# A change to a kernel

A Trainium2 kernel in Tile. Each change is traced through the code before it is run; then its result is given, and at the end why.

## The inputs

From the reference program:

~~~python
kernel_name = 'mk_perceiver_d1_seqx_r2_97bf9a'
~~~

The reference program's inputs, by name, type and shape:

~~~text
x: float32 [4, 128, 512]
ctx_1024: float32 [4, 2048, 512]
fside_BxS2_0: float32 [4, 2048]
mask_BxS2_bk0: bool [4, 2048]
L0_xattn_Wq_w: float32 [512, 512]
L0_xattn_Wq_b: float32 [512]
L0_xattn_Wkv_w: float32 [1024, 512]
L0_xattn_Wkv_b: float32 [1024]
L0_xattn_out_w: float32 [512, 512]
L0_xattn_out_b: float32 [512]
L0_attn_Wq: float32 [512, 512]
L0_attn_bq: float32 [512]
L0_attn_Wk: float32 [512, 512]
L0_attn_bk: float32 [512]
L0_attn_Wv: float32 [512, 512]
L0_attn_bv: float32 [512]
L0_attn_Wo: float32 [512, 512]
L0_attn_bo: float32 [512]
L0_ffn_gate_w: float32 [512, 8]
L0_ffn_w1: float32 [8, 512, 2048]
L0_ffn_w2: float32 [8, 2048, 512]
~~~

## The kernel

This version passes the check below. Parts that the changes do not touch are left out, as marked.

~~~python
import math
from contextlib import ExitStack
import concourse.bass as bass
import concourse.tile as tile
from concourse import mybir
from concourse._compat import with_exitstack
from concourse.masks import make_identity
F32 = mybir.dt.float32
BF16 = mybir.dt.bfloat16
I32 = mybir.dt.int32
U8 = mybir.dt.uint8
AF = mybir.ActivationFunctionType
ALU = mybir.AluOpType
AX = mybir.AxisListType
PSUM = bass.MemoryType.PSUM
P = 128
B, S, D = 4, 128, 512
SK = 2048
H, DH = 16, 32
NE, FF = 8, 2048
CAP = 32
C = D // P
KB = SK // 512
NB = SK // P
CAPS = (1, 2, 4, 4)
BASE = (0, 1, 3, 7)
GROUPS = ((0, 3), (3, 4), (7, 4))
NS = sum(CAPS)
BANKS = ("s0", "s1", "s2", "s3", "mm", "t0", "t1", "av")
LN_EPS = 1e-5
LO, HI = 1e-7, 1.0 - 1e-7
SCALE = DH**-0.5
MASKED = -3.0e38
FLOOR = -1.0e38
class Place:
    def __init__(self, tags, make, name=""):
        self.tags, self.make, self.name = tags, make, name
        self.users = 0
        self.tag = self.tile = None
        self.end = 0.0
class Step:
    def __init__(self, engines, emit, after, places):
        self.engines, self.emit, self.places = engines, emit, places
        self.after = [s for s in after if s is not None]
        self.then, self.rank, self.end, self.start = [], 0.0, None, None
        self.engine = None
        for s in self.after:
            s.then.append(self)
        for p in places:
            p.users += 1
class Plan:
    NEAR = 0.3
    HOP = 0.08
    def __init__(self, tags):
        self.free = {tag: [0.0] * n for tag, n in tags.items()}
        self.steps = []
        self.stage = None
        self.first = {}
    def step(self, engines, emit, after=(), places=()):
        s = Step(engines, emit, after, list(places))
        s.stage = self.stage
        self.steps.append(s)
        return s
    def wait(self, time, after=()):
        return self.step({None: time}, lambda e: None, after)
# ... lines 66 to 72 left out
        left = {s: len(s.after) for s in self.steps}
# ... lines 74 to 112 left out
    def emit(self, order):
        for s in order:
            for p in s.places:
                if p.tile is None:
                    p.tile = p.make(p.tag)
            s.emit(s.engine)
# ... lines 119 to 146 left out
):
    nc = tc.nc
    const = ctx.enter_context(tc.tile_pool(name="const", bufs=1))
    small = ctx.enter_context(tc.tile_pool(name="small", bufs=2))
    dram = ctx.enter_context(tc.tile_pool(name="dram", bufs=1, space=bass.MemoryType.DRAM))
    wpool = ctx.enter_context(tc.tile_pool(name="wpool", bufs=7))
    moe = ctx.enter_context(tc.tile_pool(name="moe", bufs=1))
    psum_pool = tc.tile_pool(name="psum", bufs=1, space=PSUM)
    psum = psum_pool.__enter__()
    def weight(src, name, after=None):
        t = wpool.tile([P, C, D], F32, tag="w", name=name)
        load = nc.sync.dma_start(out=t, in_=src.rearrange("(c p) o -> p c o", p=P))
        if after is not None:
            landed = mybir.DependencyInfo(mybir.DependencyClass.Sync, mybir.DependencyReason.SCHED_ONLY)
            tc.add_manual_dep(load.ins, after.ins.name, landed, reason="transfers in order")
        return t
    def columns(src, name):
        t = const.tile([P, C], F32, name=name)
        nc.scalar.dma_start(out=t, in_=src)
        return t
    def rows(src, name, tag=None):
        t = const.tile([P, D], F32, tag=tag or name, name=name)
        nc.scalar.dma_start(out=t, in_=src.partition_broadcast(P))
        return t
    turns = ["t0", "t1"]
    def bank(tag, name, shape=None):
        if tag == "tr":
            turns.append(turns.pop(0))
            tag = turns[-1]
        return psum.tile(shape or [P, 512], F32, tag=tag, name=name, bufs=1)
    nblk = B * NB
    mask_sb = const.tile([nblk, P], U8, name="mask_sb")
    side_sb = const.tile([nblk, P], F32, name="side_sb")
    nc.scalar.dma_start(out=mask_sb, in_=mask.rearrange("b (j k) -> (b j) k", k=P))
    nc.scalar.dma_start(out=side_sb, in_=side.rearrange("b (j k) -> (b j) k", k=P))
    x_in = wpool.tile([P, B, D], F32, tag="w", name="x_in")
# ... lines 183 to 185 left out
    w_kv = moe.tile([P, 2, C, D], F32, tag="wide", name="w_kv", bufs=1)
# ... lines 187 to 189 left out
    pre_pool = tc.tile_pool(name="pre", bufs=1)
    pre = pre_pool.__enter__()
    def layer_norm(dst, src, name, pool=True):
        stats = small.tile([P, nc.vector.BN_STATS_DIM], F32, tag="stats", name=f"st_{name}")
        nc.vector.bn_stats(stats, src)
        mv = small.tile([P, nc.vector.BN_AGGR_DIM], F32, tag="mv", name=f"mv_{name}")
        nc.vector.bn_aggr(mv, stats)
        rstd = small.tile([P, 1], F32, tag="rstd", name=f"rs_{name}")
# ... lines 198 to 205 left out
        )
    def transpose_rows(dst, src, name, copy=nc.vector.tensor_copy):
        pt = bank("tr", f"tp_{name}", [P, C, P])
        for c in range(C):
            nc.tensor.transpose(pt[:, c, :], src[:, c * P : (c + 1) * P], ident)
        copy(dst, pt)
    def project(lhs, rhs, name, tag="mm"):
        ps = bank(tag, f"ps_{name}", [P, D])
        for c in range(C):
            nc.tensor.matmul(ps, lhsT=lhs(c), rhs=rhs(c), start=(c == 0), stop=(c == C - 1))
        return ps
    def normalized(att_t, av, total, c, name):
        inv0 = small.tile([P, 4], F32, tag="inv0", name=f"inv0_{name}")
        nc.vector.reciprocal(inv0, total)
        inv = small.tile([P, 4, DH], F32, tag="inv", name=f"inv_{name}")
        nc.vector.tensor_copy(inv, inv0.unsqueeze(2).to_broadcast([P, 4, DH]))
        nc.tensor.matmul(
            av[:, 1, :], lhsT=inv.rearrange("p r d -> p (r d)"), rhs=ident, start=True, stop=True
        )
        inv_t = small.tile([P, S], F32, tag="inv_t", name=f"inv_t_{name}")
        nc.scalar.copy(inv_t, av[:, 1, :])
        nc.vector.tensor_mul(att_t[:, c, :], av[:, 0, :], inv_t)
    in_order = tc.manual_schedule(
        engines={mybir.EngineType.PE, mybir.EngineType.DVE, mybir.EngineType.Activation}
    )
    in_order.__enter__()
    zeros = pre.tile([nblk, P], F32, name="zeros")
    nc.vector.memset(zeros, 0.0)
    pad = pre.tile([nblk + 1, P], F32, name="pad")
    nc.vector.memset(pad, MASKED)
    ones = const.tile([P, P], F32, name="ones")
    nc.gpsimd.memset(ones, 1.0)
    def steps(name, n, row, per_row, per_col, value=1.0):
        t = pre.tile([nblk, B, n], F32, name=name)
        nc.gpsimd.affine_select(
            out=t, in_=ones[:nblk, : B * n].rearrange("p (b t) -> p b t", b=B),
            compare_op=ALU.is_ge, fill=0.0, base=row, pattern=[[per_col, B], [0, n]], channel_multiplier=per_row,
        )
        return t
    same = steps("same", NB, 0, 1, -NB)
    nc.gpsimd.affine_select(
        out=same, in_=same,
        compare_op=ALU.is_ge, fill=0.0, base=NB - 1, pattern=[[NB, B], [0, NB]], channel_multiplier=-1,
    )
    before = pre.tile([nblk, B, NB], F32, name="before")
    nc.gpsimd.affine_select(
        out=before, in_=same,
        compare_op=ALU.is_ge, fill=0.0, base=-1, pattern=[[NB, B], [1, NB]], channel_multiplier=-1,
    )
    from_b = pre.tile([nblk, B - 1], F32, name="from_b")
    nc.gpsimd.affine_select(
        out=from_b, in_=ones[:nblk, : B - 1],
        compare_op=ALU.is_ge, fill=0.0, base=-NB, pattern=[[-NB, B - 1]], channel_multiplier=1,
    )
    batch = pre.tile([nblk, 1], F32, name="batch")
    nc.vector.tensor_reduce(batch, from_b, AX.X, ALU.add)
    scratch_i = pre.tile([P, 8, P], I32, name="scratch_i")
    nc.gpsimd.iota(scratch_i[:nblk, 0, :B], pattern=[[1, B]], base=0, channel_multiplier=0)
    for p in range(B):
        nc.gpsimd.iota(
            scratch_i[:nblk, 1, BASE[p] : BASE[p] + CAPS[p]], pattern=[[1, CAPS[p]]], base=16 * p + 1, channel_multiplier=0
        )
    each = pre.tile([nblk, B], F32, name="each")
    nc.vector.tensor_copy(each, scratch_i[:nblk, 0, :B])
    codes = pre.tile([nblk, NS], F32, name="codes")
    nc.vector.tensor_copy(codes, scratch_i[:nblk, 1, :NS])
    nc.gpsimd.iota(scratch_i[:nblk, 2, :], pattern=[[0, P]], base=0, channel_multiplier=P)
    first = pre.tile([nblk, P], F32, name="first")
    nc.vector.tensor_copy(first, scratch_i[:nblk, 2, :])
    nc.gpsimd.iota(scratch_i[:, 3, :2], pattern=[[nblk, 2]], base=-nblk, channel_multiplier=1)
    past = const.tile([P, 2], F32, name="past")
    nc.vector.tensor_copy(past, scratch_i[:, 3, :2])
    part = past[:, 1:2]
    order = pre.tile([nblk, B], F32, name="order")
    nc.vector.tensor_scalar(order, each, batch, None, op0=ALU.subtract)
    first_x = pre.tile([nblk, P], F32, name="first_x")
    nc.vector.tensor_scalar(first_x, ones[:nblk, :], batch, P / NB, op0=ALU.mult, op1=ALU.mult)
    batch16 = pre.tile([nblk, 1], F32, name="batch16")
    nc.vector.tensor_scalar_mul(batch16, batch, 1.0 / NB)
    own = pre.tile([nblk, B], F32, name="own")
    nc.vector.tensor_scalar(own, each, batch, float(B), op0=ALU.is_equal, op1=ALU.mult)
    nsame = pre.tile([nblk, nblk], F32, name="nsame")
    nc.vector.tensor_scalar_mul(nsame, same.rearrange("p b t -> p (b t)"), -float(B))
    keyb_dram = dram.tile([nblk + 1, P], F32, name="keyb_dram")
    nc.gpsimd.dma_start(out=keyb_dram[nblk : nblk + 1, :], in_=pad[nblk : nblk + 1, :])
    ident = const.tile([P, P], F32, name="ident")
    make_identity(nc, ident)
    nc.gpsimd.iota(scratch_i[:, 4, :CAP], pattern=[[1, CAP]], base=1, channel_multiplier=0)
    slot = const.tile([P, CAP], F32, name="slot")
    nc.vector.tensor_copy(slot, scratch_i[:, 4, :CAP])
    eps = const.tile([P, 1], F32, name="eps")
    nc.gpsimd.memset(eps, LN_EPS)
    power = const.tile([P, 1], F32, name="power")
    nc.gpsimd.memset(power, -0.5)
    xq_bc = columns(xq_b, "xq_bc")
    xk_bc = columns(xk_b, "xk_bc")
    xv_br = rows(xv_b, "xv_br")
    xo_br = rows(xo_b, "xo_br", tag="rows_o")
    xnt = wpool.tile([P, C, B * S], F32, tag="w", name="xnt")
    mv = pre.tile([P, B, 2], F32, name="x_mv")
    rstd = pre.tile([P, B, 1], F32, name="x_rstd")
    def statistics(b):
        stats = small.tile([P, nc.vector.BN_STATS_DIM], F32, tag="stats", name=f"st_x{b}")
        nc.vector.bn_stats(stats, x_in[:, b, :])
        nc.vector.bn_aggr(mv[:, b, :], stats)
    def normalize(b):
        xn = small.tile([P, D], F32, tag="xn", name=f"xn_{b}")
        nc.vector.tensor_scalar(xn, x_in[:, b, :], mv[:, b, 0:1], rstd[:, b, :], op0=ALU.subtract, op1=ALU.mult)
        return xn
    def turn(b, xn):
        transpose_rows(xnt[:, :, b * S : (b + 1) * S], xn, f"x{b}", nc.scalar.copy)
    statistics(0)
    statistics(1)
    statistics(2)
    mask_f = pre.tile([nblk, P], F32, name="mask_f")
    nc.vector.tensor_copy(mask_f, mask_sb)
    flag = pre.tile([nblk, 1], F32, name="flag")
# ... lines 323 to 333 left out
    more = pre.tile([nblk, B], F32, name="more")
    nc.vector.tensor_add(more, ps[:nblk, :B], order)
    fewer = pre.tile([nblk, B], F32, name="fewer")
    pos = pre.tile([nblk, 1], F32, name="pos")
    nc.vector.tensor_scalar(fewer, more, 0.0, None, op0=ALU.is_lt, op1=ALU.add, accum_out=pos)
    code = pre.tile([nblk, 1], F32, name="code")
    nc.vector.tensor_scalar(code, pos, 16.0, 1.0, op0=ALU.mult, op1=ALU.add)
    nc.vector.tensor_scalar(code, code, ps_rank[:nblk, :1], flag, op0=ALU.add, op1=ALU.mult)
    chosen = pre.tile([nblk, NS], F32, name="chosen")
    taken_n = pre.tile([nblk, 1], F32, name="taken_n")
    nc.vector.tensor_scalar(chosen, codes, code, None, op0=ALU.is_equal, op1=ALU.add, accum_out=taken_n)
    at = pre.tile([nblk, B], F32, name="at")
    nc.vector.tensor_scalar(at, each, pos, None, op0=ALU.is_equal)
    ps = bank("s2", "ps_block")
    nc.tensor.matmul(ps[:, :NS], lhsT=first, rhs=chosen, start=True, stop=True)
    nc.tensor.matmul(ps[:, NS : NS + B], lhsT=first_x, rhs=at, start=True, stop=True)
    nc.vector.reciprocal(rstd, rstd)
    xn0 = normalize(0)
    block = const.tile([P, NS + B], I32, name="block")
    nc.vector.tensor_scalar(block, ps[:, : NS + B], part, None, op0=ALU.add)
    ps = bank("s3", "ps_keyrow")
    nc.tensor.matmul(ps[:NS, :1], lhsT=chosen, rhs=past[:nblk, 0:1], start=True, stop=True)
    nc.tensor.matmul(
        ps[:1, 8 : 8 + B], lhsT=batch16, rhs=at, start=True, stop=True
    )
    keyrow = const.tile([NS, 1], I32, name="keyrow")
    nc.vector.tensor_scalar(keyrow, ps[:NS, :1], float(nblk), None, op0=ALU.add)
    perm = const.tile([1, B], I32, name="perm")
    nc.vector.tensor_copy(perm, ps[:1, 8 : 8 + B])
    beyond = pre.tile([nblk, 1], F32, name="beyond")
    nc.vector.tensor_sub(beyond, flag, taken_n)
# ... lines 365 to 370 left out
    over = const.tile([P, 1], I32, name="over")
    nc.vector.tensor_copy(over, ps[:, :1])
    fits = const.tile([P, 1], F32, name="fits")
# ... lines 374 to 380 left out
    xk_bs = const.tile([P, C], F32, name="xk_bs")
    nc.scalar.mul(xk_bs, xk_bc, SCALE)
    pre_pool.__exit__(None, None, None)
    def queries():
        qt = wpool.tile([P, C, B, S], F32, tag="w", name="qt")
        for c in range(C):
            ps = project(lambda i: w_q[:, i, c * P : (c + 1) * P], lambda i: xnt[:, i, :], f"q{c}", ("s0", "s1", "s2", "s3")[c])
            nc.scalar.activation(
                qt[:, c, :, :].rearrange("p b t -> p (b t)"), ps, AF.Identity, bias=xq_bc[:, c : c + 1]
            )
            nc.sync.dma_start(
                out=q_dram.rearrange("(b p) (c t) -> p b c t", p=P, t=S)[:, :, c, :], in_=qt[:, c, :, :]
            )
    cross_stack = ExitStack()
    cxs = []
    q_dram = dram.tile([B * P, C * S], F32, name="q_dram")
    xs = const.tile([P, B, D], F32, name="xs")
    keyc_sb = const.tile([NS, P], F32, name="keyc_sb")
    keyc_dram = dram.tile([NS, P], F32, name="keyc_dram")
    def fetch(out, src, idx):
        return nc.gpsimd.indirect_dma_start(
            out=out, out_offset=None, in_=src, in_offset=bass.IndirectOffsetOnAxis(ap=idx, axis=0)
        )
    def fetch_blocks(g):
        base, n = GROUPS[g]
        cxs.append(wpool.tile([P, n, C * P], F32, tag="w", name=f"cx_{g}"))
        for w in range(n):
            last = fetch(cxs[g][:, w, :], ctx_b, block[:, base + w : base + w + 1])
        return last
    fetch_blocks(0)
    home = [
        nc.values_load(
            perm[0:1, b : b + 1], engines=[mybir.EngineType.SP], min_val=0, max_val=B - 1,
            skip_runtime_bounds_check_because="one of the batches",
        )
        for b in range(B)
    ]
    for i in range(B):
        nc.sync.dma_start(out=xs[:, i, :], in_=x[bass.ds(home[i], 1), :, :].rearrange("o t d -> (o t) d"))
    longer = dram.tile([B * S, D], F32, name="longer")
    n_over = nc.values_load(
        over[0:1, 0:1], min_val=0, max_val=nblk, skip_runtime_bounds_check_because="a count of blocks"
    )
    with tc.If(n_over > 0):
        with tc.tile_pool(name="la", bufs=1, side="right") as la:
            w_o = weight(xo_w, "w_o_l")
            xn_t = la.tile([P, C, S], F32, tag="xn_t", name="lxn_t")
            for b in range(B):
                xb = la.tile([P, D], F32, tag="xb", name=f"lxb_{b}")
                nc.sync.dma_start(out=xb, in_=x[b])
                xn = small.tile([P, D], F32, tag="xn", name=f"lxn_{b}")
                layer_norm(xn, xb, f"l{b}", pool=False)
                xn_t = la.tile([P, C, S], F32, tag="xn_t", name=f"lxn_t_{b}")
                transpose_rows(xn_t, xn, f"l{b}")
                qb = la.tile([P, C, S], F32, tag="qb", name=f"lqb_{b}")
# ... lines 436 to 443 left out
                att_t = small.tile([P, C, S], F32, tag="att_t", name=f"latt_t_{b}")
                for c in range(C):
                    av = bank("av", f"lav_{b}_{c}", [P, 2, S])
                    total = small.tile([P, 4], F32, tag="total", name=f"ltotal_{b}_{c}")
                    cs = slice(c * P, (c + 1) * P)
                    kt = la.tile([P, SK], F32, tag="kt", name=f"lkt_{b}_{c}")
                    vs = la.tile([P, NB, P], F32, tag="vs", name=f"lvs_{b}_{c}")
                    for kb in range(KB):
                        cx = la.tile([P, 4, C * P], F32, tag="cx", name=f"lcx_{b}_{c}_{kb}")
                        j0 = (b * NB + kb * 4) * P
                        nc.sync.dma_start(
                            out=cx, in_=ctx_b[j0 : j0 + 4 * P, :].rearrange("(w p) f -> p w f", p=P)
                        )
# ... lines 457 to 471 left out
                    for r in range(4):
                        rr = slice(r * DH, (r + 1) * DH)
                        n = f"{b}_{c}_{r}"
                        sc = la.tile([P, SK], F32, tag="sc", name=f"lsc_{n}")
                        top = small.tile([P, KB], F32, tag="ltop", name=f"ltop_{n}")
                        for kb in range(KB):
# ... lines 478 to 482 left out
                            bias = la.tile([P, 512], F32, tag="bias", name=f"lbias_{n}_{kb}")
                            j0 = b * NB + kb * 4
                            nc.sync.dma_start(
                                out=bias,
                                in_=keyb_dram[j0 : j0 + 4, :].rearrange("j k -> (j k)").partition_broadcast(P),
                            )
                            nc.vector.tensor_tensor_reduce(
                                out=sc[:, kb * 512 : (kb + 1) * 512], in0=ps, in1=bias, scale=1.0,
                                scalar=FLOOR, op0=ALU.add, op1=ALU.max, accum_out=top[:, kb : kb + 1],
                            )
                        ntop = small.tile([P, 1], F32, tag="lntop", name=f"lntop_{n}")
                        nc.vector.tensor_reduce(ntop, top, AX.X, ALU.max, negate=True)
                        nc.scalar.activation(sc, sc, AF.Exp, bias=ntop, accum_out=total[:, r : r + 1])
                        for kb in range(KB):
# ... lines 497 to 500 left out
                            pt = la.tile([P, 4, P], F32, tag="pt", name=f"lpt_{n}_{kb}")
                            nc.vector.tensor_copy(pt, tp)
                            for i in range(4):
                                nc.tensor.matmul(
                                    av[rr, 0, :], lhsT=vs[:, 4 * kb + i, rr], rhs=pt[:, i, :],
                                    start=(kb == 0 and i == 0), stop=(kb == KB - 1 and i == 3),
                                )
                    normalized(att_t, av, total, c, f"l{b}_{c}")
                ps = project(lambda i: att_t[:, i, :], lambda i: w_o[:, i, :], f"lo{b}")
                res = la.tile([P, D], F32, tag="res", name=f"lres_{b}")
                nc.vector.tensor_copy(res, ps)
                nc.sync.dma_start(out=longer[b * S : (b + 1) * S, :], in_=res)
            for i in range(B):
                res = la.tile([P, D], F32, tag="res", name=f"lres2_{i}")
                fetch(res, longer, block[:, NS + i : NS + i + 1])
                nc.vector.tensor_add(xs[:, i, :], xs[:, i, :], res)
    xa = cross_stack.enter_context(tc.tile_pool(name="xa", bufs=2, side="right"))
    engines = {
        mybir.EngineType.PE, mybir.EngineType.DVE, mybir.EngineType.Activation, mybir.EngineType.Pool
    }
    planned = tc.manual_schedule(engines=engines)
    planned.__enter__()
    queries()
    fetch_blocks(1)
    fetch(keyc_sb, keyb_dram, keyrow)
    nc.gpsimd.dma_start(out=keyc_dram, in_=keyc_sb)
    qg = wpool.tile([P, B, C * S], F32, tag="w", name="qg")
    for i in range(B):
        fetch(qg[:, i, :], q_dram, block[:, NS + i : NS + i + 1])
        nc.gpsimd.tensor_add(xs[:, i, :], xs[:, i, :], xo_br)
    keyb = xa.tile([P, NS * P], F32, name="keyb", bufs=1)
    nc.sync.dma_start(out=keyb, in_=keyc_dram.rearrange("j k -> (j k)").partition_broadcast(P))
    last_blocks = fetch_blocks(2)
    w_o = weight(xo_w, "w_o", after=last_blocks)
    a_wq, a_wk, a_wv, a_wo = (
        weight(w, f"a_w{n}", after=last_blocks) for n, w in enumerate((aq_w, ak_w, av_w, ao_w))
    )
    tags = {t: 1 for t in BANKS}
    tags.update(wide=1)
    plan = Plan(tags)
    PE, DVE, ACT, POOL = "PE", "DVE", "ACT", "POOL"
    def psum_tile(allowed, name, shape):
        return Place(allowed, lambda tag: psum.tile(shape, F32, tag=tag, name=name, bufs=1), name)
    def sbuf_tile(pool, tag, bufs, shape, name):
        plan.free.setdefault(tag, [0.0] * bufs)
        return Place((tag,), lambda _: pool.tile(shape, F32, tag=tag, name=name, bufs=bufs), name)
    FILL = ("mm",)
    TURN = ("t0", "t1")
    SUMS = ("av",)
    ANY = ("mm", "s3", "s2", "s1", "s0", "av", "t1", "t0")
    latest = {}
    def products(n, cost, one, places, after=(), kind=None):
        last = None
        for k in range(n):
            last = plan.step(
                {PE: cost}, lambda e, k=k: one(k), list(after) + [latest.get(kind)] if k == 0 else [last], places
            )
            if k == 0 and kind:
                latest[kind] = last
        return last
    wide = Place(("wide",), lambda _: w_kv)
    come = [plan.wait(24.0), plan.wait(46.0), plan.wait(61.0)]
    queries_come = plan.wait(52.0)
    kts, vts, group_v = {}, {}, {}
    def keys(g):
# ... lines 566 to 568 left out
        for j in range(C):
            ps = psum_tile(FILL + (() if g == 2 else ("s0", "s1", "s2", "s3")), f"k{g}_{j}", [P, n, P])
            kt = sbuf_tile(xa, "kt", 8, [P, n, P], f"kt_{g}_{j}")
            def one(k, ps=ps, j=j):
                nc.tensor.matmul(
                    ps.tile, lhsT=w_k[:, k, j * P : (j + 1) * P], rhs=cx[:, :, k * P : (k + 1) * P],
                    start=(k == 0), stop=(k == C - 1),
                )
            def scaled(e, ps=ps, kt=kt, j=j):
                nc.scalar.activation(kt.tile, ps.tile, AF.Identity, bias=xk_bs[:, j : j + 1], scale=SCALE)
            last = products(C, 0.22 * n, one, [ps, kt], [come[g]], "kt")
            wide.users += 1
            last.places.append(wide)
# ... lines 582 to 584 left out
    def values(g):
# ... lines 586 to 588 left out
        for j in range(n):
            ps = psum_tile(FILL + (() if g == 2 else ("s0", "s1", "s2", "s3")), f"v{g}_{j}", [P, D])
            vt = sbuf_tile(xa, "vt", 8, [P, D], f"vt_{g}_{j}")
            def one(k, ps=ps, j=j):
                nc.tensor.matmul(
                    ps.tile, lhsT=cx[:, j, k * P : (k + 1) * P], rhs=w_v[:, k, :], start=(k == 0), stop=(k == C - 1)
                )
            def biased(e, ps=ps, vt=vt):
                nc.vector.tensor_add(vt.tile, ps.tile, xv_br)
            last = products(C, 0.87, one, [ps, vt], [come[g]], "vt")
            wide.users += 1
            last.places.append(wide)
# ... lines 601 to 605 left out
    def cross(i, st):
        plan.stage = f"cross{i}"
        n, base = CAPS[i], BASE[i]
        per, nk = C // n, n * P
# ... lines 610 to 617 left out
        def score(e, banks=banks, st=st):
            for g in range(per):
                c = st * per + g
                _, kt, w0 = kts[base, c]
                for r in range(4):
                    rr = slice(r * DH, (r + 1) * DH)
                    nc.tensor.matmul(
                        banks[r].tile[:, g, :], lhsT=qg[rr, i, c * S : (c + 1) * S],
                        rhs=kt.tile[rr, w0 : w0 + n, :].rearrange("p w k -> p (w k)"), start=True, stop=True,
                    )
# ... lines 628 to 633 left out
        for r in range(4):
            for g in range(per):
                def shift(e, r=r, g=g, banks=banks, sc=sc, top=top):
                    nc.vector.tensor_tensor_reduce(
                        out=sc[r].tile[:, g, :], in0=banks[r].tile[:, g, :], in1=keyb[:, base * P : (base + n) * P],
                        scale=1.0, scalar=FLOOR, op0=ALU.add, op1=ALU.max, accum_out=top.tile[:, r * per + g : r * per + g + 1],
                    )
                tops.append(plan.step({DVE: 0.08 + nk / 960}, shift, [scored], [banks[r], sc[r], top]))
        def negate(e, top=top, ntop=ntop):
            nc.vector.tensor_scalar_mul(ntop.tile[:, : 4 * per], top.tile[:, : 4 * per], -1.0)
# ... lines 644 to 647 left out
                def exponential(e, r=r, g=g, sc=sc, ntop=ntop, total=total):
                    nc.scalar.activation(
                        sc[r].tile[:, g, :], sc[r].tile[:, g, :], AF.Exp, bias=ntop.tile[:, r * per + g : r * per + g + 1],
                        accum_out=total.tile[:, g, r : r + 1],
                    )
                exps[r, g] = plan.step({ACT: 0.28 + nk / 1200}, exponential, [negated], [sc[r], ntop, total])
        for pair in [range(g, min(g + 2, per)) for g in range(0, per, 2)]:
            c0, m = st * per + pair[0], len(pair)
            inv = sbuf_tile(small, "inv", 2, [P, m, 4, DH], f"inv_{i}_{c0}")
            inv_t = sbuf_tile(small, "inv_t", 2, [P, m, S], f"inv_t_{i}_{c0}")
            ip = psum_tile(TURN, f"ip_{i}_{c0}", [P, m, S])
            av = psum_tile(SUMS, f"av_{i}_{c0}", [P, m, S])
            def invert(e, pair=pair, inv=inv, m=m, c0=c0):
                inv0 = small.tile([P, m, 4], F32, tag="inv0", name=f"inv0_{i}_{c0}")
                nc.vector.reciprocal(inv0, total.tile[:, pair[0] : pair[0] + m, :])
                nc.vector.tensor_copy(inv.tile, inv0.unsqueeze(3).to_broadcast([P, m, 4, DH]))
            def spread(e, inv=inv, ip=ip, m=m):
                for k in range(m):
                    nc.tensor.matmul(
                        ip.tile[:, k, :], lhsT=inv.tile[:, k, :, :].rearrange("p r d -> p (r d)"), rhs=ident,
                        start=True, stop=True,
                    )
            def take(e, inv_t=inv_t, ip=ip):
                (nc.vector.tensor_copy if e == DVE else nc.scalar.copy)(inv_t.tile, ip.tile)
            mine = [exps[r, g] for g in pair for r in range(4)]
            t = plan.step({DVE: 0.27 + 0.12 * m}, invert, mine, [inv, total])
            t = plan.step({PE: 0.05 + 0.25 * m}, spread, [t], [ip, inv, inv_t])
            taken = plan.step({ACT: 0.14 + 0.12 * m}, take, [t], [ip, inv_t])
            sums = []
            for g in pair:
                c = st * per + g
                for w in range(n):
                    tp = psum_tile(TURN, f"tp_{i}_{c}_{w}", [P, 4, P])
                    pt = sbuf_tile(xa, "pt", 3, [P, 4, P], f"pt_{i}_{c}_{w}")
                    def turn_over(e, g=g, w=w, tp=tp):
                        for r in range(4):
                            nc.tensor.transpose(tp.tile[:, r, :], sc[r].tile[:, g, w * P : (w + 1) * P], ident)
                    def copy(e, tp=tp, pt=pt):
                        (nc.vector.tensor_copy if e == DVE else nc.scalar.copy)(pt.tile, tp.tile)
                    made, vt = vts[base + w]
                    def add_up(e, w=w, c=c, k=g - pair[0], pt=pt, av=av, vt=vt):
                        for r in range(4):
                            h = 4 * c + r
                            nc.tensor.matmul(
                                av.tile[r * DH : (r + 1) * DH, k, :], lhsT=vt.tile[:, h * DH : (h + 1) * DH],
                                rhs=pt.tile[:, r, :], start=(w == 0), stop=(w == n - 1),
                            )
# ... lines 695 to 697 left out
                    )
                    copied = plan.step({ACT: 0.56, DVE: 0.68}, copy, [turned], [tp, pt])
                    sums.append(plan.step({PE: 0.38}, add_up, [copied, made] + sums[-1:], [pt, av, vt]))
            def divide(e, c0=c0, m=m, av=av, inv_t=inv_t):
                nc.vector.tensor_mul(att.tile[:, c0 : c0 + m, :], av.tile, inv_t.tile)
            parts_done[i].append(plan.step({DVE: 0.16 + 0.13 * m}, divide, [taken] + sums[-1:], [av, inv_t, att]))
    def cross_out(i, w_o_come):
        att = atts[i]
        ps = psum_tile(TURN + FILL, f"ps_o{i}", [P, D])
        def one(k):
            nc.tensor.matmul(ps.tile, lhsT=att.tile[:, k, :], rhs=w_o[:, k, :], start=(k == 0), stop=(k == C - 1))
        def gather(e):
            nc.vector.scalar_tensor_tensor(
                xs[:, i, :], ps.tile, fits[:, 0:1], xs[:, i, :], op0=ALU.mult, op1=ALU.add
            )
        last = products(C, 0.87, one, [ps], parts_done[i] + [w_o_come])
        att.users += 1
        last.places.append(att)
        crossed[i] = plan.step({DVE: 0.75}, gather, [last], [ps])
    sa = tc.tile_pool(name="sa", bufs=1)
# ... lines 718 to 722 left out
    gw = const.tile([P, C, NE], F32, name="gw")
    nc.scalar.dma_start(out=gw, in_=gate_w)
    aq_bs = const.tile([P, C], F32, name="aq_bs")
    nc.scalar.mul(aq_bs, aq_bc, SCALE)
    def normed(b, name, after):
# ... lines 728 to 730 left out
        def statistic(e):
            stats = small.tile([P, nc.vector.BN_STATS_DIM], F32, tag="stats", name=f"st_{name}{b}")
            nc.vector.bn_stats(stats, xs[:, b, :])
            nc.vector.bn_aggr(mv.tile, stats)
            nc.vector.tensor_scalar(rstd.tile, mv.tile[:, 1:2], LN_EPS, None, op0=ALU.add)
        def root(e):
            nc.gpsimd.tensor_tensor(rstd.tile, rstd.tile, power, ALU.pow)
        def norm(e):
            nc.vector.tensor_scalar(
                xn.tile, xs[:, b, :], mv.tile[:, 0:1], rstd.tile, op0=ALU.subtract, op1=ALU.mult
            )
        t = plan.step({DVE: 1.08}, statistic, [after], [mv, rstd])
# ... lines 743 to 746 left out
        def turn_over(e):
            for c in range(C):
                nc.tensor.transpose(tp.tile[:, c, :], xn.tile[:, c * P : (c + 1) * P], ident)
        def copy(e):
            nc.scalar.copy(xt.tile, tp.tile)
        t = plan.step({PE: 0.6}, turn_over, [done], [xn, tp, xt])
        return xn, done, xt, plan.step({ACT: 0.58}, copy, [t], [tp, xt])
    def self_attention(b, fill, come):
        plan.stage = f"self{b}"
# ... lines 756 to 759 left out
        def numbers(e):
            nc.vector.tensor_tensor(roof.tile, xt.tile[:, 0, :], xt.tile[:, 0, :], ALU.is_equal)
            nc.vector.tensor_scalar_mul(roof.tile, roof.tile, HI)
        def number(e):
            nc.vector.tensor_scalar(floor.tile, xn.tile[:, 0:1], xn.tile[:, 0:1], LO, op0=ALU.is_equal, op1=ALU.mult)
            nc.vector.tensor_scalar(ceil.tile, xn.tile[:, 0:1], xn.tile[:, 0:1], HI, op0=ALU.is_equal, op1=ALU.mult)
        numbered = plan.step({DVE: 0.5}, numbers, [xt_done], [xt, roof])
        floored = plan.step({DVE: 0.3}, number, [xn_done], [xn, floor, ceil])
        made = {}
        for what, w, at in (("q", a_wq, come[0]), ("k", a_wk, come[1])):
# ... lines 770 to 772 left out
            for c in range(C):
                def one(e, c=c, ps=ps, w=w):
                    for i in range(C):
                        nc.tensor.matmul(
                            ps.tile[:, c, :], lhsT=w[:, i, c * P : (c + 1) * P], rhs=xt.tile[:, i, :],
                            start=(i == 0), stop=(i == C - 1),
                        )
                last = plan.step({PE: 0.93}, one, [xt_done, at, last], [ps, xt, y])
            def by_scalar(e, ps=ps, y=y):
                for c in range(C):
                    nc.scalar.activation(
                        y.tile[:, c, :], ps.tile[:, c, :], AF.Identity, bias=aq_bs[:, c : c + 1], scale=SCALE
                    )
            def by_vector(e, ps=ps, y=y):
                nc.vector.tensor_add(y.tile, ps.tile, ak_bc.unsqueeze(2).to_broadcast([P, C, S]))
            def clip(e, y=y):
                nc.vector.scalar_tensor_tensor(
                    y.tile, y.tile, LO, roof.tile.unsqueeze(1).to_broadcast([P, C, S]), op0=ALU.max, op1=ALU.min
                )
            t = plan.step({ACT: 1.0} if what == "q" else {DVE: 0.64}, by_scalar if what == "q" else by_vector, [last], [ps, y])
            made[what] = y, plan.step({DVE: 0.69}, clip, [t, numbered], [y, roof])
        ps = psum_tile(fill, f"ps_av{b}", [P, D])
        vs = sbuf_tile(sap, "vs", 2, [P, D], f"a_v_{b}")
        def value(k):
            nc.tensor.matmul(ps.tile, lhsT=xt.tile[:, k, :], rhs=a_wv[:, k, :], start=(k == 0), stop=(k == C - 1))
        def bias_value(e):
            nc.vector.tensor_add(vs.tile, ps.tile, av_br)
        def clip_value(e):
            nc.vector.tensor_scalar(vs.tile, vs.tile, floor.tile, ceil.tile, op0=ALU.max, op1=ALU.min)
# ... lines 802 to 808 left out
        def score(e):
            for c in range(C):
                for r in range(4):
                    rr = slice(r * DH, (r + 1) * DH)
                    nc.tensor.matmul(
                        banks[r].tile[:, c, :], lhsT=kt.tile[rr, c, :], rhs=qt.tile[rr, c, :], start=True, stop=True
                    )
        pr = [sbuf_tile(sap, "pr", 8, [P, C, S], f"a_pr_{b}_{r}") for r in range(4)]
        scored = plan.step({PE: 1.15}, score, [q_made, k_made], banks + [qt, kt] + pr)
        exps = []
        for r, p in enumerate(pr):
            def exponential(e, r=r, p=p):
                nc.scalar.activation(p.tile, banks[r].tile, AF.Exp)
            def clamp(e, p=p):
                nc.vector.tensor_scalar(p.tile, p.tile, math.exp(LO), math.exp(HI), op0=ALU.max, op1=ALU.min)
# ... lines 824 to 827 left out
        for c in range(C):
            av = psum_tile(SUMS + (FILL if fill is ANY else ()), f"a_av_{b}_{c}", [P, 2, S])
            def add_up(e, c=c, av=av):
                for r in range(4):
                    nc.tensor.matmul(
                        av.tile[r * DH : (r + 1) * DH, 1, :], lhsT=ones[:, :DH], rhs=pr[r].tile[:, c, :],
                        start=True, stop=True,
                    )
                for r in range(4):
                    h = 4 * c + r
                    nc.tensor.matmul(
                        av.tile[r * DH : (r + 1) * DH, 0, :], lhsT=vs.tile[:, h * DH : (h + 1) * DH],
                        rhs=pr[r].tile[:, c, :], start=True, stop=True,
                    )
            def divide(e, c=c, av=av):
                inv = small.tile([P, S], F32, tag="a_inv", name=f"a_inv_{b}_{c}", bufs=1)
                nc.vector.reciprocal(inv, av.tile[:, 1, :])
                nc.vector.tensor_mul(att.tile[:, c, :], av.tile[:, 0, :], inv)
            def clip(e, c=c):
                nc.vector.tensor_scalar(att.tile[:, c, :], att.tile[:, c, :], LO, HI, op0=ALU.max, op1=ALU.min)
# ... lines 848 to 850 left out
        ps_o = psum_tile(fill, f"ps_ao{b}", [P, D])
        def one(k):
            nc.tensor.matmul(ps_o.tile, lhsT=att.tile[:, k, :], rhs=a_wo[:, k, :], start=(k == 0), stop=(k == C - 1))
        def finish(e):
            y = att.tile.rearrange("p c s -> p (c s)")
            nc.vector.tensor_add(y, ps_o.tile, ao_br)
            nc.vector.tensor_scalar(y, y, LO, HI, op0=ALU.max, op1=ALU.min)
            nc.vector.tensor_add(xs[:, b, :], xs[:, b, :], y)
        last = None
        for k in range(C):
            last = plan.step({PE: 0.87}, lambda e, k=k: one(k), [last, clipped[k], come[3]], [ps_o, att])
        return plan.step({DVE: 1.8}, finish, [last], [ps_o, att])
    xin = Place(("wide",), lambda _: moe.tile([P, C, NE, B, CAP], F32, tag="wide", name="xin_t", bufs=1))
    back = moe.tile([P, NE, B, CAP], F32, name="back")
    def route(b, fill, after):
        plan.stage = f"route{b}"
        xn, _, xt, xt_done = normed(b, "f", after)
        gate = psum_tile(TURN, f"gate_{b}", [P, NE])
        probs = sbuf_tile(small, "g_prob", 4, [P, NE], f"g_prob_{b}")
        total = sbuf_tile(small, "g_sum", 4, [P, 1], f"g_total_{b}")
        ntop = sbuf_tile(small, "g_top", 4, [P, 1], f"g_top_{b}")
        def gates(e):
            for c in range(C):
                nc.tensor.matmul(
                    gate.tile, lhsT=xt.tile[:, c, :], rhs=gw[:, c, :], start=(c == 0), stop=(c == C - 1)
                )
        def highest(e):
            nc.vector.tensor_reduce(ntop.tile, gate.tile, AX.X, ALU.max, negate=True)
        def exponential(e):
            nc.scalar.activation(probs.tile, gate.tile, AF.Exp, bias=ntop.tile, accum_out=total.tile)
        def share(e):
            nc.vector.reciprocal(total.tile, total.tile)
            nc.vector.tensor_scalar_mul(probs.tile, probs.tile, total.tile)
# ... lines 884 to 887 left out
        tp = psum_tile(TURN, f"gp_tp_{b}", [P, P])
        count = sbuf_tile(small, "count", 2, [NE, S], f"count_{b}")
        def turn_over(e):
            nc.tensor.transpose(tp.tile[:NE, :], probs.tile, ident)
        def greatest(e):
            left = small.tile([NE, S], F32, tag="left", name=f"left_{b}", bufs=1)
            source = tp.tile[:NE, :]
            for n in range(CAP // 8):
                best = small.tile([NE, 8], F32, tag="best", name=f"best_{b}_{n}")
                nc.vector.max(best, source)
                nc.vector.match_replace(left, best, source, -1.0)
                source = left
            taken = small.tile([NE, S], F32, tag="taken", name=f"taken_{b}", bufs=1)
            nc.vector.tensor_scalar(taken, left, 0.0, None, op0=ALU.is_lt)
            nc.vector.tensor_tensor_scan(count.tile, ones[:NE, :], taken, 0.0, ALU.mult, ALU.add)
            nc.vector.tensor_mul(count.tile, count.tile, taken)
        t = plan.step({PE: 0.25}, turn_over, [shared], [tp, probs])
        counted = plan.step({DVE: 3.85}, greatest, [t], [tp, count])
        tp2 = psum_tile(TURN, f"gs_tp_{b}", [P, P])
        pick = sbuf_tile(small, "pick", 2, [P, NE, CAP], f"pick_{b}")
        def turn_back(e):
            nc.tensor.transpose(tp2.tile[:, :NE], count.tile, ident[:NE, :NE])
        def choose(e):
            place = small.tile([P, NE], F32, tag="place", name=f"place_{b}")
            nc.vector.tensor_copy(place, tp2.tile[:, :NE])
            nc.vector.tensor_tensor(
                pick.tile,
                place.unsqueeze(2).to_broadcast([P, NE, CAP]),
                slot.unsqueeze(1).to_broadcast([P, NE, CAP]),
                ALU.is_equal,
            )
        def weigh(e):
            nc.gpsimd.tensor_mul(
                back[:, :, b, :], pick.tile, probs.tile.unsqueeze(2).to_broadcast([P, NE, CAP])
            )
        t = plan.step({PE: 0.25}, turn_back, [counted], [tp2, count])
        chosen = plan.step({DVE: 0.65}, choose, [t], [tp2, pick])
        plan.step({POOL: 0.7}, weigh, [chosen], [pick, probs])
        for half in range(2):
            ps = psum_tile(fill, f"xin_{b}_{half}", [P, 2, NE, CAP])
            def pick_tokens(e, half=half, ps=ps):
                for i in range(2):
                    c = 2 * half + i
                    nc.tensor.matmul(
                        ps.tile[:, i, :, :], lhsT=xn.tile[:, c * P : (c + 1) * P], rhs=pick.tile, start=True, stop=True
                    )
            def copy(e, half=half, ps=ps):
                cc = slice(2 * half, 2 * half + 2)
                (nc.vector.tensor_copy if e == DVE else nc.scalar.copy)(xin.tile[:, cc, :, b, :], ps.tile)
            t = plan.step({PE: 0.96}, pick_tokens, [chosen], [xn, ps, pick])
            plan.step({DVE: 0.66, ACT: 0.58}, copy, [t], [ps, xin])
    quarters, fw, ahead = [], [], []
    def quarter(src, name):
        n = len(quarters)
        home, tag = (wpool, "w") if n // 7 % 2 else (fw[0], "fw")
        t = home.tile([P, C, 512], F32, tag=tag, name=name)
        nc.sync.dma_start(out=t, in_=src.rearrange("(c p) f -> p c f", p=P))
        quarters.append(t)
        return t
    def expert_weights(e):
        first_w = [quarter(w1[e, :, f * 512 : (f + 1) * 512], f"w1_{e}_{f}") for f in range(4)]
        second_w = [quarter(w2[e, f * 512 : (f + 1) * 512, :], f"w2_{e}_{f}") for f in range(4)]
        return first_w, second_w
    def first_experts(e):
        cross_stack.close()
        fw.append(ctx.enter_context(tc.tile_pool(name="fw", bufs=7, side="right", reuse_waits="tile")))
        ahead.append(expert_weights(0))
    for g in range(3):
        keys(g)
        values(g)
    w_o_come = plan.wait(66.0)
    come = [
        plan.wait(70.0), plan.wait(74.0), plan.wait(10.0, [group_v[0]]), plan.wait(10.0, [group_v[1]])
    ]
    for i, st in [(i, st) for i in range(B) for st in range(CAPS[i])]:
        cross(i, st)
        if st == CAPS[i] - 1:
            cross_out(i, w_o_come)
    plan.step({None: 0.0}, first_experts, [crossed[b] for b in range(B)])
    for b in range(B):
        fill = FILL if b < 2 else ANY
        route(b, fill, self_attention(b, fill, come))
    plan.first = {
        "cross0": 5, "cross1": 5, "cross2": 5, "cross3": -5, "k0": 10, "k1": -10, "k2": -5, "route0": 5,
        "route1": -5, "route2": 20, "route3": -20, "self0": 10, "self1": 5, "self2": -20, "v0": 40, "v1": 10,
    }
    plan.emit(plan.order({PE: 35.0, DVE: 25.0, ACT: 33.0, POOL: 50.0}))
    xin_t = xin.tile
    planned.__exit__(None, None, None)
    back_t = moe.tile([P, NE, S], F32, name="back_t")
    sa.__exit__(None, None, None)
    psum_pool.__exit__(None, None, None)
    fa = ctx.enter_context(tc.tile_pool(name="fa", bufs=2))
    pf = ctx.enter_context(tc.tile_pool(name="pf", bufs=2, space=PSUM))
    outs = [pf.tile([P, D], F32, tag=f"out{b}", name=f"out_{b}", bufs=1) for b in range(B)]
    for e in range(NE):
        first_w, second_w = ahead.pop()
        if e + 1 < NE:
            ahead.append(expert_weights(e + 1))
        hid = fa.tile([P, FF // P, P], F32, tag="hid", name=f"hid_{e}")
        for f in range(4):
            ph = pf.tile([P, 4, P], F32, tag="ph", name=f"ph_{e}_{f}")
            for i in range(4):
                for c in range(C):
                    nc.tensor.matmul(
                        ph[:, i, :],
                        lhsT=first_w[f][:, c, i * P : (i + 1) * P],
                        rhs=xin_t[:, c, e, :, :],
                        start=(c == 0),
                        stop=(c == C - 1),
                    )
            nc.scalar.activation(hid[:, 4 * f : 4 * f + 4, :], ph, AF.Gelu_apprx_tanh)
        if e == 0:
            for half in range(2):
                tp = pf.tile([P, 4, S], F32, tag="ph", name=f"back_tp_{half}")
                for i in range(4):
                    nc.tensor.transpose(
                        tp[:, i, :], back[:, 4 * half + i, :, :].rearrange("p b s -> p (b s)"), ident
                    )
                nc.vector.tensor_copy(back_t[:, 4 * half : 4 * half + 4, :], tp)
        py = pf.tile([P, D], F32, tag="py", name=f"py_{e}")
        for f in range(FF // P):
            nc.tensor.matmul(
                py,
                lhsT=hid[:, f, :],
                rhs=second_w[f // 4][:, f % 4, :],
                start=(f == 0),
                stop=(f == FF // P - 1),
            )
        ys = fa.tile([P, D], F32, tag="ys", name=f"ys_{e}")
        nc.vector.tensor_copy(ys, py)
        for b in range(B):
            bs = slice(b * CAP, (b + 1) * CAP)
            nc.tensor.matmul(
                outs[b], lhsT=back_t[bs, e, :], rhs=ys[bs, :], start=(e == 0), stop=(e == NE - 1)
            )
    for b in range(B):
        half_o = fa.tile([P, D], BF16, tag="half_o", name=f"half_o_{b}", bufs=B)
        nc.scalar.copy(half_o, outs[b])
        fin = fa.tile([P, D], F32, tag="fin", name=f"fin_{b}", bufs=B)
        nc.vector.tensor_add(fin, xs[:, b, :], half_o)
        nc.sync.dma_start(out=out[bass.ds(home[b], 1), :, :].rearrange("o t d -> (o t) d"), in_=fin)
def kernel(**inputs):
    import numpy as np
    import concourse.bacc as bacc
    from concourse.bass_utils import run_bass_kernel_spmd
    a = {k: np.asarray(v) for k, v in inputs.items()}
    def cols(v):
        return v.reshape(C, P).T
    wkv, bkv = a["L0_xattn_Wkv_w"], a["L0_xattn_Wkv_b"]
    laid = {
        "x": a["x"],
        "ctx_b": a["ctx_1024"].reshape(B, NB, P, C, P).transpose(0, 1, 4, 3, 2).reshape(B * NB * P, C * P),
        "side": a["fside_BxS2_0"],
        "mask": a["mask_BxS2_bk0"],
        "xq_w": a["L0_xattn_Wq_w"].T,
        "xk_w": wkv[:D].T,
        "xv_w": wkv[D:].T,
        "xo_w": a["L0_xattn_out_w"].T,
        "xq_b": cols(a["L0_xattn_Wq_b"]),
        "xk_b": cols(bkv[:D]),
        "xv_b": bkv[D:],
        "xo_b": a["L0_xattn_out_b"],
        "aq_w": a["L0_attn_Wq"].T,
        "ak_w": a["L0_attn_Wk"].T,
        "av_w": a["L0_attn_Wv"].T,
        "ao_w": a["L0_attn_Wo"].T,
        "aq_b": cols(a["L0_attn_bq"]),
        "ak_b": cols(a["L0_attn_bk"]),
        "av_b": a["L0_attn_bv"],
        "ao_b": a["L0_attn_bo"],
        "gate_w": a["L0_ffn_gate_w"].reshape(C, P, NE).transpose(1, 0, 2),
        "w1": a["L0_ffn_w1"],
        "w2": a["L0_ffn_w2"],
    }
    nc = bacc.Bacc("TRN2", target_bir_lowering=False, num_devices=1)
    arrays, args = {}, []
    for name, v in laid.items():
        v = np.ascontiguousarray(v)
        arrays[f"in_{name}"] = v
        args.append(
            nc.dram_tensor(f"in_{name}", v.shape, mybir.dt.from_np(v.dtype), kind="ExternalInput").ap()
        )
    args.append(nc.dram_tensor("out_0", (B, S, D), F32, kind="ExternalOutput").ap())
    with tile.TileContext(nc) as tc:
        perceiver_layer(tc, *args)
    r = run_bass_kernel_spmd(nc, [arrays], core_ids=[0])
    return r.results[0]["out_0"]
~~~

## The check

Each version is built for the chip and then run in the instruction-level simulator with its race detector on. The run must end, and the outputs must be finite and agree with the reference within bounds. A version can fail by a data race, a semaphore race, a deadlock, NaN or inf, wrong values, a read of memory that it has not written, or a refusal by the build. The simulator fills memory that was never written with NaN and refuses most reads of bytes that still belong to an earlier tile. Tile gives a tile its slot at its first write; tiles of one tag take their slots in the order in which the code first writes them, while other ready work may be reordered; a deadlock over slots is found when the kernel is built.

## Change 1, to the kernel above

~~~diff
--- before.py
+++ after.py
@@ -980,6 +980,14 @@
     fa = ctx.enter_context(tc.tile_pool(name="fa", bufs=2))
     pf = ctx.enter_context(tc.tile_pool(name="pf", bufs=2, space=PSUM))
     outs = [pf.tile([P, D], F32, tag=f"out{b}", name=f"out_{b}", bufs=1) for b in range(B)]
+    sums = fa.tile([P, B, D], F32, tag="sums", name="sums", bufs=1)
+    home_a = {
+        b: nc.values_load(
+            perm[0:1, b : b + 1], engines=[mybir.EngineType.Activation], min_val=0, max_val=B - 1,
+            skip_runtime_bounds_check_because="one of the batches",
+        )
+        for b in (1, 3)
+    }
     for e in range(NE):
         first_w, second_w = ahead.pop()
         if e + 1 < NE:
@@ -1005,28 +1013,51 @@
                         tp[:, i, :], back[:, 4 * half + i, :, :].rearrange("p b s -> p (b s)"), ident
                     )
                 nc.vector.tensor_copy(back_t[:, 4 * half : 4 * half + 4, :], tp)
-        py = pf.tile([P, D], F32, tag="py", name=f"py_{e}")
-        for f in range(FF // P):
-            nc.tensor.matmul(
-                py,
-                lhsT=hid[:, f, :],
-                rhs=second_w[f // 4][:, f % 4, :],
-                start=(f == 0),
-                stop=(f == FF // P - 1),
+        ys = fa.tile([P, D], F32, tag="ys", name=f"ys_{e}")
+        def second(cols, name):
+            py = pf.tile([P, D], F32, tag="py", name=name)
+            for f in range(FF // P):
+                nc.tensor.matmul(
+                    py[:, cols],
+                    lhsT=hid[:, f, :],
+                    rhs=second_w[f // 4][:, f % 4, cols],
+                    start=(f == 0),
+                    stop=(f == FF // P - 1),
+                )
+                yield
+            nc.vector.tensor_copy(ys[:, cols], py[:, cols])
+        def give_back(cols):
+            for b in range(B):
+                bs = slice(b * CAP, (b + 1) * CAP)
+                nc.tensor.matmul(
+                    outs[b][:, cols], lhsT=back_t[bs, e, :], rhs=ys[bs, cols],
+                    start=(e in (0, NE - 1)), stop=(e >= NE - 2),
+                )
+        if e + 1 < NE:
+            for _ in second(slice(0, D), f"py_{e}"):
+                pass
+            give_back(slice(0, D))
+        if e + 2 == NE:
+            for b in range(B):
+                nc.scalar.copy(sums[:, b, :], outs[b])
+    def finish(cols):
+        for b in range(B):
+            half_o = fa.tile([P, D], BF16, tag="half_o", name=f"half_o_{b}_{cols.start}")
+            nc.vector.tensor_add(half_o[:, cols], sums[:, b, cols], outs[b][:, cols])
+            nc.vector.tensor_add(xs[:, b, cols], xs[:, b, cols], half_o[:, cols])
+            queue, row = ((nc.sync, home) if b % 2 == 0 else (nc.scalar, home_a))
+            queue.dma_start(
+                out=out[bass.ds(row[b], 1), :, cols].rearrange("o t d -> (o t) d"), in_=xs[:, b, cols]
             )
-        ys = fa.tile([P, D], F32, tag="ys", name=f"ys_{e}")
-        nc.vector.tensor_copy(ys, py)
-        for b in range(B):
-            bs = slice(b * CAP, (b + 1) * CAP)
-            nc.tensor.matmul(
-                outs[b], lhsT=back_t[bs, e, :], rhs=ys[bs, :], start=(e == 0), stop=(e == NE - 1)
-            )
-    for b in range(B):
-        half_o = fa.tile([P, D], BF16, tag="half_o", name=f"half_o_{b}", bufs=B)
-        nc.scalar.copy(half_o, outs[b])
-        fin = fa.tile([P, D], F32, tag="fin", name=f"fin_{b}", bufs=B)
-        nc.vector.tensor_add(fin, xs[:, b, :], half_o)
-        nc.sync.dma_start(out=out[bass.ds(home[b], 1), :, :].rearrange("o t d -> (o t) d"), in_=fin)
+    left, right = slice(0, D // 2), slice(D // 2, D)
+    for _ in second(left, "py_left"):
+        pass
+    for f, _ in enumerate(second(right, "py_right")):
+        if f == 4:
+            give_back(left)
+            finish(left)
+    give_back(right)
+    finish(right)
 def kernel(**inputs):
     import numpy as np
     import concourse.bacc as bacc
~~~

### Trace

1. The hunks, in order.
   - Before the expert loop: a tile `sums` [P, B, D] F32 in `fa` (own tag, one slot), and `home_a`, Activation registers loaded from `perm[0:1, 1]` and `perm[0:1, 3]`.
   - Inside the loop: `ys` is requested earlier. The second product becomes the generator `second(cols, name)` over `py` and `hid`. The return product becomes `give_back(cols)`, with new start/stop flags on `outs[b]`. After e = 6, four ScalarE copies go `outs` to `sums`.
   - After the loop: `finish(cols)` makes `half_o` (BF16, now the pool's 2 slots), adds into `xs` in place, and stores half rows on SP or Activation. The tag `fin` is gone.
   - Last expert: left half, then right half, with `give_back(left)` and `finish(left)` issued inside the right half.

2. Space in `fa`, bytes per partition. Before: hid 2 x 8192, ys 2 x 2048, half_o 4 x 1024, fin 4 x 2048 = 32768. After: 16384 + 4096 + half_o 2 x 1024 + sums 8192 = 30720. The pool shrinks by 2048. PSUM: four `out` banks, two `ph`, two `py` = 8, as before. Both fit.

3. Are the names bound correctly? `second` and `give_back` read `hid`, `second_w`, `ys` and `e` from the enclosing function. For e = 0..6 they are used up within their own iteration. At e = 7 neither `e + 1 < NE` nor `e + 2 == NE` holds, so nothing is called inside the loop. After it, `e` is still 7 and the three names hold the tiles of expert 7. The outer `for f, _ in enumerate(...)` does not touch the generator's own `f`. `quarter` has its own local `home`, so `home` in `finish` is still the list of SP registers. `left` in `greatest`, `sums` in `cross` and `finish` in `self_attention` are local to those functions. The bindings hold.

4. Does the generator issue everything? For e = 0, the loop with `pass` draws 16 yields, then resumes once more, which issues `tensor_copy(ys[:, cols], py[:, cols])` before StopIteration. The left half does the same. In the right half `f == 4` falls after the fifth matmul; the remaining eleven follow, then the copy of columns 256..511. `give_back(right)` comes after that. So both halves of `ys_7` are written before they are read.

5. Flags on `outs[b]`. e = 0: start True, stop False. e = 3: both False. e = 6: start False, stop True (6 >= 6). e = 7: both True, on each half. Experts 0..6 accumulate one closed group, copied whole into `sums`. Expert 7 overwrites columns 0..255, later 256..511. Does the second start damage the left half? The Trainium skill's PSUM page says that `first_mm` clears the written-bits of the whole bank over the quadrants touched, not the data. No later matmul accumulates on those left columns, so the cleared bits cost nothing. The total is `sums` (0..6) plus `outs` (7), each term once.

6. Could expert 7 overwrite `outs` before ScalarE copied it? `nc.scalar.copy(sums[:, b, :], outs[b])` is traced before any `give_back(left)`, and the two overlap in `outs[b]`. Tile records the write after read and makes PE wait. The DVE reads of `sums` in `finish` wait on the ScalarE write in the same way.

7. Bank sharing. `finish(left)` has VectorE reading `outs[b][:, 0:256]`, while `give_back(right)` has PE writing `outs[b][:, 256:512]`: same bank, same quadrants, disjoint columns. The PSUM page calls that a collision if simultaneous. Tile, however, serializes any same-bank pair of two engines within one tensor, and both accesses go through the tensor `outs[b]`. PE therefore waits for the four left reads. The reads need only `give_back(left)`, so no cycle forms.

8. The interleaved group. While `py_right` is open after five matmuls, `give_back(left)` writes `outs[0..3]`, which are other banks. `py_right`'s bits are therefore untouched and its accumulation continues at f = 5. `give_back` uses rows b*32..b*32+31, a different row tile per b, but each b has its own bank, so no two row tiles meet in one bank.

9. Slots. `py`: py_6, py_left and py_right rotate over two slots. py_right takes the one of py_6, released by the copy to `ys_6`; that copy depends on nothing in expert 7. `ys_7` reuses `ys_5`'s slot, freed after `give_back` of e = 5. Its two halves are written separately, and PE's read of 0..255 does not overlap DVE's write of 256..511. `half_o`: eight tiles over two slots, each released by the DVE add into `xs` directly after it. No DMA reads `half_o`, so two slots cannot block.

10. Operand legality. `tensor_add(half_o, sums, outs[b])` has one PSUM input and one SBUF input, with a BF16 output in SBUF; the narrow-write warning concerns PSUM outputs only. It is elementwise and has no reduction or accumulator, so it is not a low-precision accumulation. `xs + half_o` reads two SBUF tensors, both from partition 0, so the different-quadrant hang does not apply. The second product has a 256-column output within one bank, and `second_w[...][:, f % 4, cols]` has the same width.

11. Rounding. Before: bf16 of the full sum, then added to `xs`. After: fp32 `sums + outs`, written as bf16, then added to `xs`. There is one rounding at the same place. The partial sum in `sums` is F32, so only the fp32 summation shape changes.

12. The stores. `finish(left)` stores `xs[:, b, 0:256]`; `finish(right)` later writes `xs[:, b, 256:512]` in place. The ranges are disjoint, so the earlier DMA's source is not changed. Each store follows its own DVE add and Tile gives it the wait. Plain stores without a cast are allowed on SP and Activation.

13. Do stores on two queues meet in DRAM? Issuing engine gives no order between DMAs on two queues. The rows come from `perm`, which is the batch order computed from `at` (`each` equal to `pos`). Batches 0 and 2 use SP registers, 1 and 3 Activation ones, from the same tile. Its four values are distinct when the positions are, which the old stores also needed to fill `out`. For one b the two halves are columns 0..255 and 256..511. Actual bytes never overlap, and any conservative edge only adds a wait.

14. `home_a`: keys 1 and 3 match `b % 2 == 1`. The engine is Activation, and its DMA is `nc.scalar`. `perm` lives in `const` (one slot, never released) and was written by `tensor_copy` long before. Its load is on the consumer's own engine. Two more registers on ScalarE are few, though the allocation itself is not shown.

15. Weighing. The riskiest new access is PE's start=True write of the right columns into banks whose left columns VectorE is still reading. Tile's same-bank serialization within `outs[b]` closes it, and data survives the clearing of the bits. The copy to `sums` at `e + 2 == NE` closes the split of the sum. What remains is the builder's treatment of dynamic rows on two queues, where the real bytes are disjoint. The forecast is that this version passes.

Verdict before the run: it passes the check (chance of passing: 90 in 100).

### Result

The version passed the check.

## Why change 1 passed

A near version failed with a data race:

~~~text
PsumBankConflict: PSUM bank conflict (core 0): PE WRITE(out_00_9363) and the earlier PE WRITE(out_00_9363) both use PSUM bank 0, partitions 0-31, and nothing orders them: the earlier instruction is PE instruction #1097 and engine PE is only synchronized with PE instructions through #1092. PSUM collision: two Tensor Engine matmuls from different row tiles (stationary operands at SBUF partitions 0 and 32, tiling mode 32x128) write the same PSUM bank quadrant (partitions 0-127 and 0-127) without ordering. The PE array runs different row tiles of one tiling mode concurrently; on trn2 this is NRT error 1004 (PSUM_COLLISION) at 4 or more fp32 columns per matmul and silently wrong sums at 1-2 colum [cut]
~~~

From that version to this one:

~~~diff
--- before.py
+++ after.py
@@ -980,16 +980,13 @@
     fa = ctx.enter_context(tc.tile_pool(name="fa", bufs=2))
     pf = ctx.enter_context(tc.tile_pool(name="pf", bufs=2, space=PSUM))
-    halves = slice(0, D // 2), slice(D // 2, D)
-    outs = {}
-    for side in range(2):
-        for pair in range(2):
-            both = pf.tile([P, 2, D // 2], F32, tag=f"out{side}{pair}", name=f"out_{side}{pair}", bufs=1)
-            outs[side, 2 * pair], outs[side, 2 * pair + 1] = both[:, 0, :], both[:, 1, :]
-    right_row = const.tile([P, B], I32, name="right_row")
-    nc.gpsimd.tensor_scalar(right_row, block[:, NS:], 2, 1, op0=ALU.mult, op1=ALU.add)
-    home_2 = nc.values_load(
-        perm[0:1, 2:3], engines=[mybir.EngineType.Activation], min_val=0, max_val=B - 1,
-        skip_runtime_bounds_check_because="one of the batches",
-    )
+    outs = [pf.tile([P, D], F32, tag=f"out{b}", name=f"out_{b}", bufs=1) for b in range(B)]
+    sums = fa.tile([P, B, D], F32, tag="sums", name="sums", bufs=1)
+    home_a = {
+        b: nc.values_load(
+            perm[0:1, b : b + 1], engines=[mybir.EngineType.Activation], min_val=0, max_val=B - 1,
+            skip_runtime_bounds_check_because="one of the batches",
+        )
+        for b in (1, 3)
+    }
     for e in range(NE):
         first_w, second_w = ahead.pop()
@@ -1030,47 +1027,36 @@
                 yield
             nc.vector.tensor_copy(ys[:, cols], py[:, cols])
-        def give_back(*parts):
-            for side, b in parts:
-                bs, cols = slice(b * CAP, (b + 1) * CAP), halves[side]
-                opens = (side + b) % 2 == 0
+        def give_back(cols):
+            for b in range(B):
+                bs = slice(b * CAP, (b + 1) * CAP)
                 nc.tensor.matmul(
-                    outs[side, b], lhsT=back_t[bs, e, :], rhs=ys[bs, cols],
-                    start=(e == 0 and opens), stop=(e == NE - 1 and not opens),
+                    outs[b][:, cols], lhsT=back_t[bs, e, :], rhs=ys[bs, cols],
+                    start=(e in (0, NE - 1)), stop=(e >= NE - 2),
                 )
         if e + 1 < NE:
             for _ in second(slice(0, D), f"py_{e}"):
                 pass
-            give_back((0, 0), (0, 2), (1, 1), (1, 3), (0, 1), (0, 3), (1, 0), (1, 2))
-    ends = [
-        (
-            fa.tile([P, D], BF16, tag="half_o", name=f"half_o_{b}", bufs=B),
-            fa.tile([P, D], F32, tag="fin", name=f"fin_{b}", bufs=B),
-        )
-        for b in range(B)
-    ]
-    def finish(side, b, engine=nc.vector):
-        (half_o, fin), cols = ends[b], halves[side]
-        nc.scalar.copy(half_o[:, cols], outs[side, b])
-        engine.tensor_add(fin[:, cols], xs[:, b, cols], half_o[:, cols])
-        return fin[:, cols]
-    def store(queue, row, cols, fin):
-        queue.dma_start(out=out[bass.ds(row, 1), :, cols].rearrange("o t d -> (o t) d"), in_=fin)
-    for _ in second(halves[0], "py_left"):
+            give_back(slice(0, D))
+        if e + 2 == NE:
+            for b in range(B):
+                nc.scalar.copy(sums[:, b, :], outs[b])
+    def finish(cols):
+        for b in range(B):
+            half_o = fa.tile([P, D], BF16, tag="half_o", name=f"half_o_{b}_{cols.start}")
+            nc.vector.tensor_add(half_o[:, cols], sums[:, b, cols], outs[b][:, cols])
+            nc.vector.tensor_add(xs[:, b, cols], xs[:, b, cols], half_o[:, cols])
+            queue, row = ((nc.sync, home) if b % 2 == 0 else (nc.scalar, home_a))
+            queue.dma_start(
+                out=out[bass.ds(row[b], 1), :, cols].rearrange("o t d -> (o t) d"), in_=xs[:, b, cols]
+            )
+    left, right = slice(0, D // 2), slice(D // 2, D)
+    for _ in second(left, "py_left"):
         pass
-    for f, _ in enumerate(second(halves[1], "py_right")):
-        if f == 5:
-            give_back((0, 0), (0, 2), (0, 1), (0, 3))
-            for b in range(B):
-                store(nc.sync, home[b], halves[0], finish(0, b))
-    give_back((1, 1), (1, 3), (1, 0), (1, 2))
-    half_rows = out.rearrange("b t (h d) -> (b t h) d", h=2)
-    for b in range(B):
-        if b % 2:
-            nc.gpsimd.indirect_dma_start(
-                out=half_rows, out_offset=bass.IndirectOffsetOnAxis(ap=right_row[:, b : b + 1], axis=0),
-                in_=finish(1, b, nc.gpsimd), in_offset=None,
-            )
-        else:
-            store(nc.sync if b == 0 else nc.scalar, home[b] if b == 0 else home_2, halves[1], finish(1, b))
+    for f, _ in enumerate(second(right, "py_right")):
+        if f == 4:
+            give_back(left)
+            finish(left)
+    give_back(right)
+    finish(right)
 def kernel(**inputs):
     import numpy as np
~~~

The easiest place to break was the set of small products in `give_back`. Each takes 32 rows, `bs = slice(b * CAP, (b + 1) * CAP)`, so b picks the row tile: partitions 0, 32, 64 or 96. Products from different row tiles can run concurrently, and queue order on PE does not separate their writes to one bank. The message states this rule, and the PSUM page has it too.

This version keeps `outs = [pf.tile([P, D], F32, tag=f"out{b}", ...)]`. Each [128, 512] fp32 tile fills one 2 KiB bank. Bank b is therefore written only from row tile b, for every expert and for both halves. The same line protected the kernel before the change.

The near version packed two batches into one bank: `both = pf.tile([P, 2, D // 2], ...)` held `outs[side, 2 * pair]` and `outs[side, 2 * pair + 1]`. The message names `out_00` and stationary operands at partitions 0 and 32, which are b = 0 and b = 1 of side 0. Ordering the calls `(0, 0), (0, 2), (1, 1), (1, 3), (0, 1)` put other products between them but no wait. PE was synchronized only through #1092, while the earlier write was #1097. Which expert's call it was is not printed.

The split sum also holds: experts 0 to 6 are copied to `sums` before expert 7 starts each half afresh.

The trace in hindsight. The forecast was right. Step 8 decided it: "each b has its own bank, so no two row tiles meet in one bank", which is exactly what the near version lacked. The last step instead ranked the PE write beside VectorE's read as riskiest; that access is real and step 7 closes it, but the near run broke at the place of step 8. The pass settles, for the simulator, the doubts over stores on two queues with dynamic rows and over the extra Activation registers; how the chip behaves is not run.

To carry over. When small products whose stationary operands start at different 32-partition rows are regrouped or their output tiles packed, check that, within one tiling mode, each PSUM bank quadrant is written from one row tile only, or that a real wait or an explicit drain separates the writes; spacing them in PE's queue is no wait.
